# A change to a kernel

A Trainium2 kernel in Tile for eight cores. Each change is traced through the code before it is run; then its result is given, and at the end why.

## The inputs

From the reference program:

~~~python
kernel_name = 'mk_cond_resid_d4_seqx_r2_b9a6c9'
~~~

The reference program's inputs, by name, type and shape, before any split over the cores:

~~~text
x: bfloat16 [128, 128, 2048]
cond_128: bfloat16 [128, 128]
fside_S_0: bfloat16 [128]
L0_cond_weight: bfloat16 [128, 32, 9]
L0_cond_c_weight: bfloat16 [128, 128]
L1_cond_W0: bfloat16 [128, 128]
L1_cond_b0: bfloat16 [128]
L1_cond_W1: bfloat16 [128, 128]
L1_cond_b1: bfloat16 [128]
L1_cond_W2: bfloat16 [128, 8]
L1_cond_b2: bfloat16 [8]
L1_cond_weight: bfloat16 [8, 128, 128, 1]
L1_cond_bias_k: bfloat16 [8, 128]
L2_cond_W0: bfloat16 [128, 128]
L2_cond_b0: bfloat16 [128]
L2_cond_W1: bfloat16 [128, 128]
L2_cond_b1: bfloat16 [128]
L2_cond_W2: bfloat16 [128, 8]
L2_cond_b2: bfloat16 [8]
L2_cond_weight: bfloat16 [8, 128, 128, 1]
L2_cond_bias_k: bfloat16 [8, 128]
L3_cond_weight: bfloat16 [128, 32, 9]
L3_cond_c_weight: bfloat16 [128, 128]
~~~

## The kernel

This version passes the check below.

~~~python
from contextlib import ExitStack
from concourse import bass, mybir
from concourse.libnrt import ArmIdentity, get_dma_mask_from_physical
from concourse.masks import make_identity
NB = 18
NSLOT = 4
NRING = 9
NARMS = 128
L = 2048
H = L // 4
BF = mybir.dt.bfloat16
F32 = mybir.dt.float32
ACTF = mybir.ActivationFunctionType
ALU = mybir.AluOpType
AX = mybir.AxisListType
ET = mybir.EngineType
def input_shard_spec():
    return {}
def _routes():
    arms = [ArmIdentity(k, n=NARMS) for k in range(NARMS)]
    return {a.logical: a for a in arms}
def kernel(tc, ins, outs):
    nc = tc.nc
    out = outs[0]
    x = ins["x"]
    with ExitStack() as es:
        pool = es.enter_context(tc.tile_pool(name="keep", bufs=1))
        pbig = es.enter_context(tc.tile_pool(name="pbig", bufs=6, space=bass.MemoryType.PSUM))
        psml = es.enter_context(tc.tile_pool(name="psml", bufs=2, space=bass.MemoryType.PSUM))
        def ps_small(shape, dt, name):
            return psml.tile(shape, dt, name=name, tag="psml")
        def pbig_tile(name, shape=(128, H), dt=F32):
            return pbig.tile(list(shape), dt, name=name, tag="pbig")
        def sb(name, shape, dt=BF, tag=None):
            return pool.tile(shape, dt, name=name, tag=tag or name)
        def pair(name, shape, dt=BF):
            return [sb(f"{name}{i}", shape, dt) for i in range(2)]
        rbuf = sb("rbuf", [128, NSLOT, 7, L])
        o_ring = [sb(f"o{i}", [128, L]) for i in range(NRING)]
        xn = pair("xn", [128, L])
        X_t = pair("X", [128, 4, 514])
        P_t = pair("P", [128, 4, 514])
        y_t = pair("y", [128, 4, H])
        acc_t = pair("acc", [128, 128], F32)
        m0_t = pair("m0", [128, 128])
        m1_t = pair("m1", [128, 128])
        MT_t = pair("MT", [128, 128])
        bm_t = pair("bm", [128, 4], F32)
        ident = sb("ident", [128, 128])
        cond = sb("cond", [128, 128])
        W0 = pair("W0", [128, 128])
        W1 = pair("W1", [128, 128])
        W2 = sb("W2", [128, 2, 8])
        brow = sb("brow", [1, 5, 128])
        b2row = sb("b2row", [1, 2, 8])
        bk = sb("bk", [8, 2, 128])
        wn = pair("wn", [128, 32, 9])
        wp = pair("wp", [128, 16, 32])
        cw = pair("cw", [128, 128])
        wk = pair("wk", [128, 8, 128])
        w2T = sb("w2T", [128, 8, 128])
        Wt = pair("Wt", [128, 12, 128])
        onesb = sb("onesb", [1, 128])
        warm = sb("warm", [1, 8], F32)
        S = sb("S", [128, 4, 32])
        G = sb("G", [128, 4], F32)
        condT = sb("condT", [128, NB])
        bias = sb("bias", [128, 2, NB], F32)
        ex = sb("ex", [128, 2, NB, 8], F32)
        att = sb("att", [128, 2, NB, 8], F32)
        rs = sb("rs", [128, 2, NB], F32)
        bkT = sb("bkT", [128, 2, 8], F32)
        bv = sb("bv", [128, 2, NB], F32)
        b1v = sb("b1v", [128, NB])
        b2rep = sb("b2rep", [128, 4, NB], F32)
        dg = o_ring[NRING - 1][:].rearrange("p (i k c) -> p i k c", i=2, k=8)
        zeros = o_ring[0]
        ident_sq = ident[:, 0:128]
        def load_x(r, p):
            b = p * 2 + r if r < 2 else p * 16 + (r - 2)
            nc.sync.dma_start(out=xn[r % 2][:], in_=x[bass.ds(b, 1), :, :].rearrange("o c l -> (o c) l"))
        def load_wk(i):
            nc.sync.dma_start(
                out=wk[i][:],
                in_=ins[f"L{i + 1}_cond_weight"][:, :, :, :].rearrange("k o i u -> o k (i u)"),
            )
        phys = _routes()
        es.enter_context(tc.manual_schedule())
        nc.vector.memset(zeros[:, 0:128], 0.0)
        nc.scalar.dma_start(out=cond[:], in_=ins["cond_128"][:, :])
        nc.scalar.activation(warm[:], zeros[0:1, 0:8], ACTF.Gelu)
        for i, ln in ((0, "L0"), (1, "L3")):
            nc.sync.dma_start(out=wn[i][:], in_=ins[f"{ln}_cond_weight"][:, :, :])
        pid_sp = nc.sync.partition_id()
        for i in (0, 1):
            nc.scalar.dma_start(out=W0[i][:], in_=ins[f"L{i + 1}_cond_W0"][:, :])
        for i in (0, 1):
            nc.scalar.dma_start(out=W1[i][:], in_=ins[f"L{i + 1}_cond_W1"][:, :])
        load_x(0, pid_sp)
        for i in (0, 1):
            nc.scalar.dma_start(out=W2[:, i, :], in_=ins[f"L{i + 1}_cond_W2"][:, :])
        for i, ln in ((0, "L0"), (1, "L3")):
            nc.scalar.dma_start(out=cw[i][:], in_=ins[f"{ln}_cond_c_weight"][:, :])
        for i in (0, 1):
            nc.sync.dma_start(out=b2row[:, i, :], in_=ins[f"L{i + 1}_cond_b2"][:].unsqueeze(0))
        load_wk(0)
        load_wk(1)
        for i in (0, 1):
            nc.gpsimd.dma_start(out=brow[:, i, :], in_=ins[f"L{i + 1}_cond_b0"][:].unsqueeze(0))
        make_identity(nc, ident_sq)
        nc.gpsimd.dma_start(out=brow[:, 4, :], in_=ins["fside_S_0"][:].unsqueeze(0))
        for i in (0, 1):
            nc.gpsimd.dma_start(out=brow[:, 2 + i, :], in_=ins[f"L{i + 1}_cond_b1"][:].unsqueeze(0))
        for i in (0, 1):
            nc.gpsimd.dma_start(out=bk[:, i, :], in_=ins[f"L{i + 1}_cond_bias_k"][:, :])
        nc.vector.memset(onesb[:], 1.0)
        for P in X_t + P_t:
            nc.vector.memset(P[:, :, 0:1], 0.0)
            nc.vector.memset(P[:, :, 513:514], 0.0)
        for w in wp:
            nc.vector.memset(w[:, 0:3, :], 0.0)
            nc.vector.memset(w[:, 12:16, :], 0.0)
        nc.vector.memset(G[:], 0.0)
        for g in range(4):
            nc.vector.memset(G[32 * g : 32 * g + 32, g : g + 1], 1.0)
        pid = nc.partition_id()
        load_x(1, pid_sp)
        def warm_pe(n):
            pz = ps_small([128, 128], F32, "pz")
            for _ in range(n):
                nc.tensor.matmul(pz[:], lhsT=zeros[:, 0:128], rhs=zeros[:, 0:128], start=True, stop=True)
        def evac(eng, o, i, b=None):
            if eng == "A":
                if b is None:
                    nc.scalar.copy(o, i)
                else:
                    nc.scalar.activation(o, i, ACTF.Identity, bias=b)
            elif b is None:
                nc.vector.tensor_copy(o, i)
            else:
                nc.vector.tensor_scalar(o, i, b, None, op0=ALU.add)
        def wp_fill(i, eng):
            eng.tensor_copy(wp[i][:, 3:12, :], wn[i][:].rearrange("p c t -> p t c"))
            eng.tensor_tensor(wp[i][:, 7, :], wp[i][:, 7, :], S[:, 0, :], op=ALU.add)
        def conv_weights(i, engs):
            for a in range(0, 12, 4):
                pw = pbig_tile("pw", (128, 4, 128), BF)
                for b in range(4):
                    nc.tensor.transpose(
                        pw[:, b, :],
                        wp[i][:, a + b : a + b + 4, :].rearrange("p t c -> p (t c)"),
                        ident_sq,
                    )
                evac(engs[a // 4], Wt[i][:, a : a + 4, :], pw[:])
        def conv_bias():
            pc = ps_small([128, 2, 128], BF, "pc")
            for i in (0, 1):
                nc.tensor.transpose(pc[:, i, :], cw[i][:], ident_sq)
            cwT = sb("cwT", [128, 2, 128])
            nc.vector.tensor_copy(cwT[:], pc[:])
            pb = ps_small([128, 2, NB], F32, "pb")
            for i in (0, 1):
                nc.tensor.matmul(pb[:, i, :], lhsT=cwT[:, i, :], rhs=condT[:], start=True, stop=False)
                nc.tensor.matmul(
                    pb[:, i, :], lhsT=brow[:, 4, :], rhs=onesb[:, 0:NB], start=False, stop=True
                )
            nc.vector.tensor_copy(bias[:], pb[:])
        def mlp(W, rhs, rows, h):
            ph = ps_small([128, 2, NB], F32, "ph")
            for i in (0, 1):
                nc.tensor.matmul(ph[:, i, :], lhsT=W[i][:], rhs=rhs(i), start=True, stop=False)
                nc.tensor.matmul(
                    ph[:, i, :], lhsT=brow[:, rows + i, :], rhs=onesb[:, 0:NB], start=False, stop=True
                )
            nc.scalar.activation(h[:], ph[:], ACTF.Gelu)
        def logits(r0, n):
            lg = ps_small([128, 2, n, 8], F32, "lg")
            direct = n == 1
            for i in (0, 1):
                for r in range(n):
                    if direct:
                        nc.tensor.matmul(
                            lg[:, i, r, :], lhsT=onesb[:], rhs=b2row[:, i, :], start=True, stop=False
                        )
                    nc.tensor.matmul(
                        lg[:, i, r, :],
                        lhsT=h2[:, i, r0 + r : r0 + r + 1].broadcast_to([128, 128]),
                        rhs=W2[:, i, :],
                        start=not direct,
                        stop=True,
                    )
            return lg
        def shifted_logits(src, r0, n):
            mx = sb(f"mx{r0}", [128, 2, n], F32)
            d = sb(f"d{r0}", [128, 2, n, 8], F32) if n == 1 else src
            nc.vector.tensor_reduce(mx[:], src[:], axis=AX.X, op=ALU.max)
            nc.vector.tensor_tensor(
                d[:], src[:], mx[:].unsqueeze(3).broadcast_to([128, 2, n, 8]), op=ALU.subtract
            )
            return d
        def normalise(r0, n):
            rr = slice(r0, r0 + n)
            mx = sb(f"sm{r0}", [128, 2, n], F32)
            nc.vector.tensor_reduce(mx[:], ex[:, :, rr, :], axis=AX.X, op=ALU.add)
            nc.vector.reciprocal(rs[:, :, rr], mx[:])
        def attention(r0, n):
            rr = slice(r0, r0 + n)
            nc.vector.tensor_tensor(
                att[:, :, rr, :],
                ex[:, :, rr, :],
                rs[:, :, rr].unsqueeze(3).broadcast_to([128, 2, n, 8]),
                op=ALU.mult,
            )
        def mix_bias(r0, n):
            rr = slice(r0, r0 + n)
            pr = sb(f"pr{r0}", [128, 2, n, 8], F32, tag=f"d{r0}")
            nc.vector.tensor_tensor(
                pr[:], att[:, :, rr, :], bkT[:].unsqueeze(2).broadcast_to([128, 2, n, 8]), op=ALU.mult
            )
            nc.vector.tensor_reduce(bv[:, :, rr], pr[:], axis=AX.X, op=ALU.add)
            nc.vector.tensor_copy(b1v[:, rr], bv[:, 0, rr])
            gb = sb(f"gb{r0}", [128, 4, n])
            nc.vector.tensor_tensor(
                gb[:],
                G[:].unsqueeze(2).broadcast_to([128, 4, n]),
                bv[:, 1, rr].unsqueeze(1).broadcast_to([128, 4, n]),
                op=ALU.mult,
            )
            return gb
        def mix_bias_mm(gb, r0, n):
            rr = slice(r0, r0 + n)
            p4 = ps_small([128, 4, n], F32, "p4")
            nc.tensor.matmul(p4[:], lhsT=S[:].rearrange("p a b -> p (a b)"), rhs=gb[:], start=True, stop=True)
            nc.vector.tensor_copy(b2rep[:, :, rr], p4[:])
        def mats_mm(r):
            m0, m1, MT, bm = m0_t[r % 2], m1_t[r % 2], MT_t[r % 2], bm_t[r % 2]
            pm = ps_small([128, 132], F32, "pm")
            nc.tensor.matmul(pm[:, 0:128], lhsT=m0[:, 0:128], rhs=m1[:], start=True, stop=True)
            for g in range(4):
                for j in range(4):
                    nc.tensor.matmul(
                        pm[32 * j : 32 * j + 32, 128 + g : 129 + g],
                        lhsT=m1[:, 32 * g : 32 * g + 32],
                        rhs=b1v[:, r : r + 1],
                        start=True,
                        stop=True,
                    )
            nc.scalar.copy(MT[:], pm[:, 0:128])
            nc.vector.tensor_tensor(bm[:], pm[:, 128:132], b2rep[:, :, r], op=ALU.add)
        def stt_ops(r):
            ops = []
            for k in range(8):
                for i, w in ((0, wk[0]), (1, w2T)):
                    m = (m0_t, m1_t)[i][r % 2][:, 0:128]
                    acc = acc_t[i]
                    def op(i=i, k=k, w=w, m=m, acc=acc):
                        nc.vector.scalar_tensor_tensor(
                            m if k == 7 else acc[:],
                            w[:, k, :],
                            att[:, i, r, k : k + 1],
                            ident_sq if k == 0 else acc[:],
                            op0=ALU.mult,
                            op1=ALU.add,
                        )
                    ops.append(op)
            return ops
        queue = []
        def pop(n):
            for _ in range(min(n, len(queue))):
                queue.pop(0)()
        def poly_g(r, g, eng):
            ps = pbig_tile("psx")
            xv = xn[r % 2][:].rearrange("p (m j) -> p j m", j=4)
            for j in range(4):
                nc.tensor.matmul(
                    ps[32 * j : 32 * j + 32, :],
                    lhsT=ident[:, 32 * g : 32 * g + 32],
                    rhs=xv[:, j, :],
                    start=True,
                    stop=True,
                )
            evac(eng, X_t[r % 2][:, g, 1:513], ps[:])
        def conv_jp(i, r, jp, eng, lo=0, hi=H):
            src = (X_t, P_t)[i][r % 2]
            if i == 0:
                dst = y_t[r % 2][:, jp, lo:hi]
            else:
                dst = o_ring[r % NRING][:].rearrange("p (m j) -> p m j", j=4)[:, lo:hi, jp]
            ps = pbig_tile("psc")
            for s in range(3):
                for g in range(4):
                    nc.tensor.matmul(
                        ps[32 * g : 32 * g + 32, 0 : hi - lo],
                        lhsT=Wt[i][:, 4 * s - jp + 3, 32 * g : 32 * g + 32],
                        rhs=src[:, g, s + lo : s + hi],
                        start=s == 0,
                        stop=s == 2,
                    )
            evac(eng, dst, ps[:, 0 : hi - lo], bias[:, i, r : r + 1])
        def mix_g(r, g, eng, lo=0, hi=H):
            y, MT, bm = y_t[r % 2], MT_t[r % 2], bm_t[r % 2]
            ps = pbig_tile("psm")
            for j in range(4):
                nc.tensor.matmul(
                    ps[32 * j : 32 * j + 32, 0 : hi - lo],
                    lhsT=MT[:, 32 * g : 32 * g + 32],
                    rhs=y[:, j, lo:hi],
                    start=True,
                    stop=True,
                )
            evac(eng, P_t[r % 2][:, g, 1 + lo : 1 + hi], ps[:, 0 : hi - lo], bm[:, g : g + 1])
        def body(r, hi, poly_ahead=True, bias_late=False):
            for g in range(4):
                mix_g(r, g, "ADAA"[g])
                if g == 1:
                    pop(4)
            if r + 1 < hi:
                for jp in range(4):
                    conv_jp(0, r + 1, jp, "ADAA"[jp])
                    if jp == 1:
                        pop(4)
            if r + 2 < hi and poly_ahead:
                for g in range(4):
                    poly_g(r + 2, g, "ADAA"[g])
                    if g == 1:
                        pop(4)
                if r + 4 < hi:
                    load_x(r + 4, pid)
            for jp in range(4):
                conv_jp(1, r, jp, "ADAA"[jp])
                if jp == 1:
                    pop(16)
                    if bias_late:
                        mix_bias_mm(gb2, 2, NB - 2)
                    if r + 1 < hi:
                        mats_mm(r + 1)
            if r + 2 < hi:
                queue.extend(stt_ops(r + 2))
        warm_pe(14)
        for g in range(4):
            q = slice(32 * g, 32 * g + 32)
            nc.vector.tensor_copy(S[q, :, :], ident[q, q].unsqueeze(1).broadcast_to([32, 4, 32]))
        pt = ps_small([128, 128], BF, "pt")
        nc.tensor.transpose(pt[:], cond[:], ident_sq)
        nc.vector.tensor_copy(condT[:, 0:2], pt[:, bass.ds(pid * 2, 2)])
        nc.vector.tensor_copy(condT[:, 2:NB], pt[:, bass.ds(pid * 16, 16)])
        wp_fill(0, nc.vector)
        wp_fill(1, nc.vector)
        warm_pe(5)
        h1 = sb("h1", [128, 2, NB])
        h2 = sb("h2", [128, 2, NB])
        mlp(W0, lambda i: condT[:], 0, h1)
        conv_weights(0, "ADA")
        conv_weights(1, "DAD")
        poly_g(0, 0, "A")
        mlp(W1, lambda i: h1[:, i, :], 2, h2)
        nc.scalar.activation(warm[:], onesb[:, 0:8], ACTF.Exp)
        conv_bias()
        poly_g(0, 1, "D")
        poly_g(0, 2, "D")
        lg = logits(0, 1)
        d0 = shifted_logits(lg, 0, 1)
        nc.scalar.activation(ex[:, :, 0:1, :], d0[:], ACTF.Exp)
        poly_g(0, 3, "D")
        halves = [(i, k) for i in (0, 1) for k in range(8)]
        for i, k in halves[:10]:
            nc.vector.tensor_scalar(dg[:, i, k, :], ident_sq, ex[:, i, 0, k : k + 1], None, op0=ALU.mult)
        for i, k in halves[10:]:
            nc.scalar.activation(dg[:, i, k, :], ident_sq, ACTF.Copy, scale=ex[:, i, 0, k : k + 1])
        conv_jp(0, 0, 0, "A")
        normalise(0, 1)
        attention(0, 1)
        pk = ps_small([128, 2, 8], BF, "pk")
        for i in (0, 1):
            nc.tensor.transpose(pk[:, i, :], bk[:, i, :], ident[0:8, 0:8])
        nc.vector.tensor_copy(bkT[:], pk[:])
        gb0 = mix_bias(0, 1)
        conv_jp(0, 0, 1, "A")
        pa = ps_small([128, 256], F32, "pa")
        for k in range(8):
            nc.tensor.matmul(pa[:, 0:128], lhsT=dg[:, 0, k, :], rhs=wk[0][:, k, :], start=k == 0, stop=k == 7)
        conv_jp(0, 0, 2, "D")
        for k in range(8):
            nc.tensor.matmul(pa[:, 128:256], lhsT=wk[1][:, k, :], rhs=dg[:, 1, k, :], start=k == 0, stop=k == 7)
        conv_jp(0, 0, 3, "A")
        for i, m in ((0, m0_t[0]), (1, m1_t[0])):
            nc.vector.scalar_tensor_tensor(
                m[:, 0:128],
                pa[:, 128 * i : 128 * i + 128],
                rs[:, i, 0:1],
                ident_sq,
                op0=ALU.mult,
                op1=ALU.add,
            )
        mix_bias_mm(gb0, 0, 1)
        mats_mm(0)
        mid, edge = H // 2, H // 2 + 16
        for g in range(4):
            mix_g(0, g, "ADAD"[g], 0, edge)
        for g in range(4):
            mix_g(0, g, "ADAD"[g], edge, H)
        for jp in range(4):
            conv_jp(1, 0, jp, "ADAD"[jp], 0, mid)
        lg = logits(1, 1)
        d1 = shifted_logits(lg, 1, 1)
        for jp in range(4):
            conv_jp(1, 0, jp, "ADAD"[jp], mid, H)
        nc.scalar.activation(ex[:, :, 1:2, :], d1[:], ACTF.Exp)
        normalise(1, 1)
        attention(1, 1)
        gb1 = mix_bias(1, 1)
        for a in (0, 4):
            pw = pbig_tile("pw2", (128, 4, 128), BF)
            for b in range(4):
                nc.tensor.transpose(pw[:, b, :], wk[1][:, a + b, :], ident_sq)
            evac("AD"[a // 4], w2T[:, a : a + 4, :], pw[:])
        queue.extend(stt_ops(1))
        for g in range(4):
            poly_g(1, g, "AADA"[g])
        pop(8)
        for jp in range(4):
            conv_jp(0, 1, jp, "AAAD"[jp])
        lg = logits(2, NB - 2)
        pb2 = ps_small([128, 2, 8], F32, "pb2")
        nc.tensor.matmul(pb2[:], lhsT=onesb[:], rhs=b2row[:], start=True, stop=True)
        b2all = sb("b2all", [128, 2, 8], F32)
        nc.vector.tensor_copy(b2all[:], pb2[:])
        d2 = sb("d2", [128, 2, NB - 2, 8], F32)
        nc.vector.tensor_tensor(
            d2[:], lg[:], b2all[:].unsqueeze(2).broadcast_to([128, 2, NB - 2, 8]), op=ALU.add
        )
        pop(8)
        mix_bias_mm(gb1, 1, 1)
        mats_mm(1)
        load_x(2, pid)
        for g in range(4):
            poly_g(2, g, "AADA"[g])
        shifted_logits(d2, 2, NB - 2)
        nc.scalar.activation(ex[:, :, 2:NB, :], d2[:], ACTF.Exp)
        normalise(2, NB - 2)
        attention(2, NB - 2)
        gb2 = mix_bias(2, NB - 2)
        queue.extend(stt_ops(2))
        with tc.collective(replica_groups=[list(range(8))], shared_outs=[rbuf[:]], sems=2 * NSLOT + 3) as cc:
            recv, credit, done = cc.sems[:NSLOT], cc.sems[NSLOT : 2 * NSLOT], cc.sems[2 * NSLOT]
            piece = cc.sems[2 * NSLOT + 1 :]
            cols = [slice(0, L // 2), slice(L // 2, L)]
            def exchange(lo, hi):
                for arm in tc.SwitchCoreId(engines=[ET.Pool, ET.SP], n=NARMS):
                    rank = arm.logical % 8
                    base = arm.logical - rank
                    root = phys[base]
                    if rank != 0:
                        mask = get_dma_mask_from_physical(int(arm), int(root))
                        for r in range(lo, hi):
                            s = r % NSLOT
                            if r >= NSLOT:
                                cc.wait_inc(credit[s], 1, block_collective=True)
                            for c, sem in zip(cols, piece) if r == 0 else [(slice(0, L), recv[s])]:
                                cc.remote_dma(
                                    rbuf[:, s, rank - 1, c],
                                    o_ring[r % NRING][:, c],
                                    remote_sem=sem,
                                    pid=root.pa.pnc,
                                    routing_id=root.pa.rid,
                                    dma_engine_mask=mask,
                                )
                        continue
                    peers = [phys[base + p] for p in range(1, 8)]
                    tot = sum(bin(get_dma_mask_from_physical(int(q), int(arm))).count("1") for q in peers)
                    sent = 0
                    for r in range(lo, hi):
                        s = r % NSLOT
                        for c, sem in zip(cols, piece) if r == 0 else [(slice(0, L), recv[s])]:
                            if r < 2:
                                nc.sync.dma_start(out=out[r, :, c], in_=o_ring[r][:, c])
                            cc.wait_inc(sem, tot, acquire=[rbuf[:, s, :, c]])
                            for p in range(1, 8):
                                b = 2 * p + r if r < 2 else 16 * p + r - 2
                                nc.sync.dma_start(out=out[b, :, c], in_=rbuf[:, s, p - 1, c])
                        if r + NSLOT < NB:
                            for p, q in enumerate(peers):
                                m = get_dma_mask_from_physical(int(arm), int(q))
                                cc.remote_sem_update(
                                    credit[s],
                                    pid=q.pa.pnc,
                                    routing_id=q.pa.rid,
                                    dma_engine_mask=m & -m,
                                    release=[rbuf[:, s, p, :]],
                                    local_sem=done,
                                )
                                sent += 1
                    if sent:
                        cc.wait_inc(done, sent, block_collective=True)
            cut = NRING
            body(1, NB, poly_ahead=False, bias_late=True)
            with tc.If(pid > 0):
                load_x(3, pid)
                load_x(4, pid)
                for g in range(4):
                    poly_g(3, g, "ADAD"[g])
                load_x(5, pid)
                for r in range(2, cut):
                    body(r, NB)
            exchange(0, cut)
            with tc.If(pid > 0):
                for r in range(cut, NB):
                    body(r, NB)
            exchange(cut, NB)
~~~

## The check

Each version is built for the chip and then run in the instruction-level simulator with its race detector on. The run must end, and the outputs must be finite and agree with the reference within bounds. A version can fail by a data race, a semaphore race, a deadlock, NaN or inf, wrong values, a read of memory that it has not written, or a refusal by the build. The simulator fills memory that was never written with NaN and refuses most reads of bytes that still belong to an earlier tile. Tile gives a tile its slot at its first write; tiles of one tag take their slots in the order in which the code first writes them, while other ready work may be reordered; a deadlock over slots is found when the kernel is built. The race detector takes semaphore waits and drains, with what follows from them, as order. Queue order serves between TensorE's matmuls and transposes, except in the row-tile case below; on another engine it does not order a compute instruction's write after an earlier compute instruction's read, whatever the distance. It also counts as data races, when nothing orders them, two engines on one PSUM bank and 32-partition quadrant, reads included; two matmuls from different row tiles of one tiling mode into one bank and quadrant; and two Pool instructions in which different Q7 cores both read or both write the same 16 partitions, the cores being counted from each operand's start partition. A wait on an engine's compute instruction covers its earlier compute instructions. Most reads of SBUF or PSUM bytes last written under another tensor's name are refused, padding included.

## Change 1, to the kernel above

~~~diff
--- before.py
+++ after.py
@@ -89,42 +89,42 @@
         nc.vector.memset(zeros[:, 0:128], 0.0)
         nc.scalar.dma_start(out=cond[:], in_=ins["cond_128"][:, :])
         nc.scalar.activation(warm[:], zeros[0:1, 0:8], ACTF.Gelu)
+        nc.sync.dma_start(out=wn[0][:], in_=ins["L0_cond_weight"][:, :, :])
+        pid_sp = nc.sync.partition_id()
+        for i in (0, 1):
+            nc.scalar.dma_start(out=W0[i][:], in_=ins[f"L{i + 1}_cond_W0"][:, :])
+        for i in (0, 1):
+            nc.scalar.dma_start(out=W1[i][:], in_=ins[f"L{i + 1}_cond_W1"][:, :])
+        for i in (0, 1):
+            nc.scalar.dma_start(out=W2[:, i, :], in_=ins[f"L{i + 1}_cond_W2"][:, :])
+        load_x(0, pid_sp)
         for i, ln in ((0, "L0"), (1, "L3")):
-            nc.sync.dma_start(out=wn[i][:], in_=ins[f"{ln}_cond_weight"][:, :, :])
-        pid_sp = nc.sync.partition_id()
-        for i in (0, 1):
-            nc.scalar.dma_start(out=W0[i][:], in_=ins[f"L{i + 1}_cond_W0"][:, :])
-        for i in (0, 1):
-            nc.scalar.dma_start(out=W1[i][:], in_=ins[f"L{i + 1}_cond_W1"][:, :])
-        load_x(0, pid_sp)
-        for i in (0, 1):
-            nc.scalar.dma_start(out=W2[:, i, :], in_=ins[f"L{i + 1}_cond_W2"][:, :])
-        for i, ln in ((0, "L0"), (1, "L3")):
-            nc.scalar.dma_start(out=cw[i][:], in_=ins[f"{ln}_cond_c_weight"][:, :])
-        for i in (0, 1):
-            nc.sync.dma_start(out=b2row[:, i, :], in_=ins[f"L{i + 1}_cond_b2"][:].unsqueeze(0))
+            nc.sync.dma_start(out=cw[i][:], in_=ins[f"{ln}_cond_c_weight"][:, :])
         load_wk(0)
         load_wk(1)
+        load_x(1, pid_sp)
+        make_identity(nc, ident_sq)
         for i in (0, 1):
             nc.gpsimd.dma_start(out=brow[:, i, :], in_=ins[f"L{i + 1}_cond_b0"][:].unsqueeze(0))
-        make_identity(nc, ident_sq)
+        for i in (0, 1):
+            nc.gpsimd.dma_start(out=brow[:, 2 + i, :], in_=ins[f"L{i + 1}_cond_b1"][:].unsqueeze(0))
+        for i in (0, 1):
+            nc.gpsimd.dma_start(out=b2row[:, i, :], in_=ins[f"L{i + 1}_cond_b2"][:].unsqueeze(0))
         nc.gpsimd.dma_start(out=brow[:, 4, :], in_=ins["fside_S_0"][:].unsqueeze(0))
-        for i in (0, 1):
-            nc.gpsimd.dma_start(out=brow[:, 2 + i, :], in_=ins[f"L{i + 1}_cond_b1"][:].unsqueeze(0))
+        nc.gpsimd.dma_start(out=wn[1][:], in_=ins["L3_cond_weight"][:, :, :])
         for i in (0, 1):
             nc.gpsimd.dma_start(out=bk[:, i, :], in_=ins[f"L{i + 1}_cond_bias_k"][:, :])
+        pid_v = nc.vector.partition_id()
         nc.vector.memset(onesb[:], 1.0)
+        for w in wp:
+            nc.vector.memset(w[:, 0:3, :], 0.0)
+            nc.vector.memset(w[:, 12:16, :], 0.0)
         for P in X_t + P_t:
             nc.vector.memset(P[:, :, 0:1], 0.0)
             nc.vector.memset(P[:, :, 513:514], 0.0)
-        for w in wp:
-            nc.vector.memset(w[:, 0:3, :], 0.0)
-            nc.vector.memset(w[:, 12:16, :], 0.0)
         nc.vector.memset(G[:], 0.0)
         for g in range(4):
             nc.vector.memset(G[32 * g : 32 * g + 32, g : g + 1], 1.0)
-        pid = nc.partition_id()
-        load_x(1, pid_sp)
         def warm_pe(n):
             pz = ps_small([128, 128], F32, "pz")
             for _ in range(n):
@@ -175,7 +175,7 @@
             nc.scalar.activation(h[:], ph[:], ACTF.Gelu)
         def logits(r0, n):
             lg = ps_small([128, 2, n, 8], F32, "lg")
-            direct = n == 1
+            direct = n == 2
             for i in (0, 1):
                 for r in range(n):
                     if direct:
@@ -192,7 +192,7 @@
             return lg
         def shifted_logits(src, r0, n):
             mx = sb(f"mx{r0}", [128, 2, n], F32)
-            d = sb(f"d{r0}", [128, 2, n, 8], F32) if n == 1 else src
+            d = sb(f"d{r0}", [128, 2, n, 8], F32) if n == 2 else src
             nc.vector.tensor_reduce(mx[:], src[:], axis=AX.X, op=ALU.max)
             nc.vector.tensor_tensor(
                 d[:], src[:], mx[:].unsqueeze(3).broadcast_to([128, 2, n, 8]), op=ALU.subtract
@@ -336,53 +336,73 @@
                         mats_mm(r + 1)
             if r + 2 < hi:
                 queue.extend(stt_ops(r + 2))
-        warm_pe(14)
+        warm_pe(16)
         for g in range(4):
             q = slice(32 * g, 32 * g + 32)
             nc.vector.tensor_copy(S[q, :, :], ident[q, q].unsqueeze(1).broadcast_to([32, 4, 32]))
+        wp_fill(0, nc.vector)
         pt = ps_small([128, 128], BF, "pt")
         nc.tensor.transpose(pt[:], cond[:], ident_sq)
-        nc.vector.tensor_copy(condT[:, 0:2], pt[:, bass.ds(pid * 2, 2)])
-        nc.vector.tensor_copy(condT[:, 2:NB], pt[:, bass.ds(pid * 16, 16)])
-        wp_fill(0, nc.vector)
-        wp_fill(1, nc.vector)
-        warm_pe(5)
+        nc.vector.tensor_copy(condT[:, 0:2], pt[:, bass.ds(pid_v * 2, 2)])
+        nc.vector.tensor_copy(condT[:, 2:NB], pt[:, bass.ds(pid_v * 16, 16)])
+        warm_pe(3)
         h1 = sb("h1", [128, 2, NB])
         h2 = sb("h2", [128, 2, NB])
+        conv_weights(0, "DDD")
         mlp(W0, lambda i: condT[:], 0, h1)
-        conv_weights(0, "ADA")
-        conv_weights(1, "DAD")
-        poly_g(0, 0, "A")
+        warm_pe(5)
         mlp(W1, lambda i: h1[:, i, :], 2, h2)
         nc.scalar.activation(warm[:], onesb[:, 0:8], ACTF.Exp)
+        lg = logits(0, 2)
+        d0 = shifted_logits(lg, 0, 2)
+        nc.scalar.activation(ex[:, :, 0:2, :], d0[:], ACTF.Exp)
+        halves = [(i, k) for i in (0, 1) for k in range(8)]
+        def diag(sel, eng):
+            for i, k in sel:
+                e = ex[:, i, 0, k : k + 1]
+                if eng == "A":
+                    nc.scalar.activation(dg[:, i, k, :], ident_sq, ACTF.Copy, scale=e)
+                else:
+                    v = nc.vector if eng == "D" else nc.gpsimd
+                    v.tensor_scalar(dg[:, i, k, :], ident_sq, e, None, op0=ALU.mult)
+        diag(halves[0:3], "D")
+        diag(halves[13:16], "P")
+        poly_g(0, 0, "A")
+        poly_g(0, 1, "D")
+        poly_g(0, 2, "A")
+        poly_g(0, 3, "D")
+        diag(halves[3:9], "D")
+        diag(halves[9:13], "A")
+        pid = nc.partition_id()
         conv_bias()
-        poly_g(0, 1, "D")
-        poly_g(0, 2, "D")
-        lg = logits(0, 1)
-        d0 = shifted_logits(lg, 0, 1)
-        nc.scalar.activation(ex[:, :, 0:1, :], d0[:], ACTF.Exp)
-        poly_g(0, 3, "D")
-        halves = [(i, k) for i in (0, 1) for k in range(8)]
-        for i, k in halves[:10]:
-            nc.vector.tensor_scalar(dg[:, i, k, :], ident_sq, ex[:, i, 0, k : k + 1], None, op0=ALU.mult)
-        for i, k in halves[10:]:
-            nc.scalar.activation(dg[:, i, k, :], ident_sq, ACTF.Copy, scale=ex[:, i, 0, k : k + 1])
+        wp_fill(1, nc.gpsimd)
         conv_jp(0, 0, 0, "A")
-        normalise(0, 1)
-        attention(0, 1)
+        normalise(0, 2)
+        m1acc = acc_t[0]
+        for k in range(8):
+            if k == 0:
+                nc.gpsimd.tensor_scalar(m1acc[:], wk[0][:, k, :], ex[:, 0, 1, 0:1], None, op0=ALU.mult)
+            else:
+                nc.gpsimd.scalar_tensor_tensor(
+                    m1acc[:], wk[0][:, k, :], ex[:, 0, 1, k : k + 1], m1acc[:], op0=ALU.mult, op1=ALU.add
+                )
+        nc.gpsimd.scalar_tensor_tensor(
+            m0_t[1][:, 0:128], m1acc[:], rs[:, 0, 1:2], ident_sq, op0=ALU.mult, op1=ALU.add
+        )
+        attention(0, 2)
         pk = ps_small([128, 2, 8], BF, "pk")
         for i in (0, 1):
             nc.tensor.transpose(pk[:, i, :], bk[:, i, :], ident[0:8, 0:8])
         nc.vector.tensor_copy(bkT[:], pk[:])
-        gb0 = mix_bias(0, 1)
+        gb0 = mix_bias(0, 2)
         conv_jp(0, 0, 1, "A")
         pa = ps_small([128, 256], F32, "pa")
         for k in range(8):
             nc.tensor.matmul(pa[:, 0:128], lhsT=dg[:, 0, k, :], rhs=wk[0][:, k, :], start=k == 0, stop=k == 7)
         conv_jp(0, 0, 2, "D")
+        conv_jp(0, 0, 3, "A")
         for k in range(8):
             nc.tensor.matmul(pa[:, 128:256], lhsT=wk[1][:, k, :], rhs=dg[:, 1, k, :], start=k == 0, stop=k == 7)
-        conv_jp(0, 0, 3, "A")
         for i, m in ((0, m0_t[0]), (1, m1_t[0])):
             nc.vector.scalar_tensor_tensor(
                 m[:, 0:128],
@@ -392,34 +412,33 @@
                 op0=ALU.mult,
                 op1=ALU.add,
             )
-        mix_bias_mm(gb0, 0, 1)
+        mix_bias_mm(gb0, 0, 2)
         mats_mm(0)
+        conv_weights(1, "DAD")
         mid, edge = H // 2, H // 2 + 16
         for g in range(4):
             mix_g(0, g, "ADAD"[g], 0, edge)
+        for jp in range(4):
+            conv_jp(1, 0, jp, "ADAD"[jp], 0, mid)
         for g in range(4):
             mix_g(0, g, "ADAD"[g], edge, H)
-        for jp in range(4):
-            conv_jp(1, 0, jp, "ADAD"[jp], 0, mid)
-        lg = logits(1, 1)
-        d1 = shifted_logits(lg, 1, 1)
-        for jp in range(4):
-            conv_jp(1, 0, jp, "ADAD"[jp], mid, H)
-        nc.scalar.activation(ex[:, :, 1:2, :], d1[:], ACTF.Exp)
-        normalise(1, 1)
-        attention(1, 1)
-        gb1 = mix_bias(1, 1)
         for a in (0, 4):
             pw = pbig_tile("pw2", (128, 4, 128), BF)
             for b in range(4):
                 nc.tensor.transpose(pw[:, b, :], wk[1][:, a + b, :], ident_sq)
             evac("AD"[a // 4], w2T[:, a : a + 4, :], pw[:])
-        queue.extend(stt_ops(1))
+        for jp in range(4):
+            conv_jp(1, 0, jp, "ADAD"[jp], mid, H)
+        load_x(2, pid)
+        queue.extend(stt_ops(1)[1::2])
         for g in range(4):
-            poly_g(1, g, "AADA"[g])
+            poly_g(1, g, "ADAA"[g])
         pop(8)
         for jp in range(4):
-            conv_jp(0, 1, jp, "AAAD"[jp])
+            conv_jp(0, 1, jp, "AADA"[jp])
+        mats_mm(1)
+        for g in range(4):
+            poly_g(2, g, "ADAD"[g])
         lg = logits(2, NB - 2)
         pb2 = ps_small([128, 2, 8], F32, "pb2")
         nc.tensor.matmul(pb2[:], lhsT=onesb[:], rhs=b2row[:], start=True, stop=True)
@@ -429,22 +448,23 @@
         nc.vector.tensor_tensor(
             d2[:], lg[:], b2all[:].unsqueeze(2).broadcast_to([128, 2, NB - 2, 8]), op=ALU.add
         )
-        pop(8)
-        mix_bias_mm(gb1, 1, 1)
-        mats_mm(1)
-        load_x(2, pid)
-        for g in range(4):
-            poly_g(2, g, "AADA"[g])
         shifted_logits(d2, 2, NB - 2)
         nc.scalar.activation(ex[:, :, 2:NB, :], d2[:], ACTF.Exp)
         normalise(2, NB - 2)
         attention(2, NB - 2)
         gb2 = mix_bias(2, NB - 2)
         queue.extend(stt_ops(2))
-        with tc.collective(replica_groups=[list(range(8))], shared_outs=[rbuf[:]], sems=2 * NSLOT + 3) as cc:
-            recv, credit, done = cc.sems[:NSLOT], cc.sems[NSLOT : 2 * NSLOT], cc.sems[2 * NSLOT]
-            piece = cc.sems[2 * NSLOT + 1 :]
+        nsem = 7 * NSLOT + NSLOT + 1 + 7
+        with tc.collective(replica_groups=[list(range(8))], shared_outs=[rbuf[:]], sems=nsem) as cc:
+            recv = [cc.sems[7 * k : 7 * k + 7] for k in range(NSLOT)]
+            credit = cc.sems[7 * NSLOT : 8 * NSLOT]
+            done = cc.sems[8 * NSLOT]
+            early = cc.sems[8 * NSLOT + 1 :]
             cols = [slice(0, L // 2), slice(L // 2, L)]
+            def parts(r):
+                if r == 0:
+                    return [(cols[0], early), (cols[1], recv[0])]
+                return [(slice(0, L), recv[r % NSLOT])]
             def exchange(lo, hi):
                 for arm in tc.SwitchCoreId(engines=[ET.Pool, ET.SP], n=NARMS):
                     rank = arm.logical % 8
@@ -456,27 +476,27 @@
                             s = r % NSLOT
                             if r >= NSLOT:
                                 cc.wait_inc(credit[s], 1, block_collective=True)
-                            for c, sem in zip(cols, piece) if r == 0 else [(slice(0, L), recv[s])]:
+                            for c, sems in parts(r):
                                 cc.remote_dma(
                                     rbuf[:, s, rank - 1, c],
                                     o_ring[r % NRING][:, c],
-                                    remote_sem=sem,
+                                    remote_sem=sems[rank - 1],
                                     pid=root.pa.pnc,
                                     routing_id=root.pa.rid,
                                     dma_engine_mask=mask,
                                 )
                         continue
                     peers = [phys[base + p] for p in range(1, 8)]
-                    tot = sum(bin(get_dma_mask_from_physical(int(q), int(arm))).count("1") for q in peers)
+                    incs = [bin(get_dma_mask_from_physical(int(q), int(arm))).count("1") for q in peers]
                     sent = 0
                     for r in range(lo, hi):
                         s = r % NSLOT
-                        for c, sem in zip(cols, piece) if r == 0 else [(slice(0, L), recv[s])]:
+                        for c, sems in parts(r):
                             if r < 2:
                                 nc.sync.dma_start(out=out[r, :, c], in_=o_ring[r][:, c])
-                            cc.wait_inc(sem, tot, acquire=[rbuf[:, s, :, c]])
                             for p in range(1, 8):
                                 b = 2 * p + r if r < 2 else 16 * p + r - 2
+                                cc.wait_inc(sems[p - 1], incs[p - 1], acquire=[rbuf[:, s, p - 1, c]])
                                 nc.sync.dma_start(out=out[b, :, c], in_=rbuf[:, s, p - 1, c])
                         if r + NSLOT < NB:
                             for p, q in enumerate(peers):
~~~

### Trace

**Step 1. The hunks, in order.**
- Prologue: DMAs change queue. `cw` goes to sync, `b2row` and `wn[1]` to gpsimd, `load_x(1, pid_sp)` moves earlier; `pid_v` is new; memsets are reordered.
- `logits`, `shifted_logits`: `n == 1` becomes `n == 2`.
- Set-up: rows 0 and 1 share logits, exp, `normalise`, `attention` and `mix_bias`. `diag` splits `dg` over DVE, ACT and Pool. `wp_fill(1, nc.gpsimd)` is new. A Pool chain builds `m0_t[1]` through `acc_t[0]`. `pid` is read later.
- Row 0 and 1 code: halves reordered, `conv_weights(1)` later, queue takes `stt_ops(1)[1::2]`, the `gb1` block is removed.
- Collective: 40 semaphores, one per peer and slot plus `early`; waits per peer.

**Step 2. Is every prologue buffer still written before use?** `W0`, `W1`, `W2`, `cw`, `wk`, `brow` rows 0 to 4, `b2row`, `bk`, `wn[0]`, `wn[1]` and `xn[0:2]` each keep one write ahead of all readers. No DMA moved to sync casts: `cw` is BF as before, and sync already loaded BF tiles such as `wn` and `xn`. `pid_v` is a vector register and is used only in the two vector copies of `pt`. `pid` is defined before `load_x(2, pid)`, its first use. The dependencies between queues come from Tile's tracking, not from queue order.

**Step 3. The two-row logits.** `lg` is [128,2,2,8], 32 fp32, one bank. For each (i,r), `onesb` times `b2row` has `start=True`, then the `h2` matmul has `start=False`. The first clears bits over the whole bank; does that hurt (0,0) when (0,1) starts? The Trainium skill's PSUM page says bits are cleared, not data, and (0,0) is complete by then. The groups run one after another, so nothing is lost. `d0` is [128,2,2,8], its exp fills `ex[:, :, 0:2, :]`. For n = 16, `direct` is false, each matmul starts its own group, and `d` is `src`, that is `d2` in SBUF. The bias there is still added by `b2all`.

**Step 4. Shapes for two rows.** `normalise(0, 2)` writes `rs[:, :, 0:2]`, `attention` writes `att` rows 0 and 1. `pr0` has tag `d0` and the same shape [128,2,2,8]; its slot is taken after `d0` was read by the exp, and `pr0` is written whole before its reduce. `bkT` is copied from `pk` before `mix_bias(0, 2)`. `gb0` is [128,4,2], `p4` is [128,4,2], `b2rep[:, :, 0:2]` and `b1v[:, 0:2]` are filled. So the removed `gb1` path leaves nothing unwritten for `mats_mm(1)`.

**Step 5. `dg`.** Three on DVE (0 to 2), 13 to 15 on Pool, 3 to 8 on DVE, 9 to 12 on ACT: all sixteen, once each. Pool reads `ident_sq` and `ex` in SBUF, no PSUM. The scalar is `ex[:, i, 0, k]`, unnormalised, and the later step multiplies by `rs[:, i, 0:1]`, as before. The pieces are disjoint columns of `o_ring[8]`, first rewritten at r = 8.

**Step 6. The Pool chain.** k = 0 writes `m1acc` whole, k = 1 to 7 add in place in F32, then `m0_t[1] = m1acc * rs[:, 0, 1:2] + ident`. That equals the old sum of `att * wk` plus identity. `normalise(0, 2)` precedes it in the code. Are the in-place steps a race between Q7 cores? Every operand starts at partition 0, so core k meets its own 16 partitions throughout. Is `scalar_tensor_tensor` legal on Pool? All operands are SBUF, and the scalar is fp32 [128,1]. The Trainium skill does not say whether Pool has this instruction; this stays the unclosed risk.

**Step 7. `acc_t[0]` and the queue.** `stt_ops` alternates i = 0, 1, so `[1::2]` gives eight i = 1 operations, on `acc_t[1]`, reading `w2T` and `att` row 1. `w2T` is filled on both halves before the append. `pop(8)` empties the queue ahead of `mats_mm(1)`, with `m1_t[1]` written at k = 7. `stt_ops(2)` next uses `acc_t[0]`, tracked against the Pool read. The old count of 16 for row 1 is now 8 here plus the Pool half.

**Step 8. `wp_fill(1, nc.gpsimd)`.** It reads `wn[1]`, loaded by a gpsimd DMA, and `S`, written on DVE before; its memsets of rows 0:3 and 12:16 come earlier. `conv_weights(1)` follows it and precedes the first `conv_jp(1, ...)`. `conv_weights(0)` and `conv_bias` precede `conv_jp(0, 0, 0)`.

**Step 9. Halves of row 0.** The first `mix_g` writes P columns 1 to 272. `conv_jp(1, 0, .., 0, 256)` reads columns up to 257 at s = 2, with column 0 memset. The second `mix_g` supplies 273 to 512 before the second half. Moving the first conv between them is covered.

**Step 10. PSUM slots.** Tag `psml` has two. `lg` at n = 16 and `pb2` live together, and `d2` reads `lg` before another is written; `pa` is alone across the convs. `pm` of `mats_mm(1)` is evacuated before. `pbig` tiles are each evacuated at once. No cycle shows.

**Step 11. Is an `xn` or `X_t` overwritten too soon?** `load_x(2)` writes `xn[0]` after all four `poly_g(0)`; `poly_g(2)` writes `X_t[0]` after `conv_jp(0, 0)`. `xn[1]` is reloaded only after `poly_g(1)`.

**Step 12. Semaphore indices.** nsem = 28 + 4 + 1 + 7 = 40. `recv[3]` is 21:28, credit 28:32, `done` 32, `early` 33:40. Rank 7 uses index 6. Forty fits the 256 a core has, though the builder's share is not printed.

**Step 13. Can another increment meet a wait?** Peer p at r = 0 raises `early[p-1]` by its mask count, then `recv[0][p-1]`. The root waits `incs[p-1]` from the same mask pair on each. At r = 4 `recv[0][p-1]` is raised again, but the sender first waits `credit[0]`, sent after the root's r = 0 waits. Slot 1 goes r = 1, 5, 9 in the same way, and slots 2 and 3 likewise with their own rows; r = 17 uses slot 1 after the credit for r = 13. The wait acquires `rbuf[:, s, p - 1, c]`, exactly what the next DMA reads, and the release covers that peer's slice after both halves. One sender per semaphore is stricter than the old sum.

**Step 14. Weighing.** No printed line gives a race, an unwritten read or a wrong value. The riskiest new access is the Pool chain on `acc_t[0]` and `m0_t[1]`, closed in order by `normalise(0, 2)` before it and by tracked reads in `mats_mm(1)`. Reuse of `recv[0]` is closed by `cc.wait_inc(credit[s], 1, ...)`. A refusal of `scalar_tensor_tensor` on Pool is the leading alternative. The forecast is a pass.

Verdict before the run: it passes the check (chance of passing: 75 in 100).

### Result

The version was refused by the build.

~~~text
ValueError: I-381: Engine Pool is invalid for TensorScalarPtr instruction. Must be DVE. A scalar_tensor_tensor runs only on the Vector engine (DVE), and the compiler refuses the program. Use nc.vector.scalar_tensor_tensor
~~~

## Trying a fix

Step 6 left this open: I-381 refuses TensorScalarPtr on Pool, which is the form of both `nc.gpsimd.scalar_tensor_tensor` calls, at k = 1 to 7 and for `m0_t[1]`. Pool needs separate multiplies and adds. `acc_t[1]`, idle until the first `pop(8)`, can hold the F32 products without new SBUF space.

~~~diff
--- before.py
+++ after.py
@@ -379,15 +379,12 @@
         conv_jp(0, 0, 0, "A")
         normalise(0, 2)
-        m1acc = acc_t[0]
+        m1acc, m1prod = acc_t
         for k in range(8):
-            if k == 0:
-                nc.gpsimd.tensor_scalar(m1acc[:], wk[0][:, k, :], ex[:, 0, 1, 0:1], None, op0=ALU.mult)
-            else:
-                nc.gpsimd.scalar_tensor_tensor(
-                    m1acc[:], wk[0][:, k, :], ex[:, 0, 1, k : k + 1], m1acc[:], op0=ALU.mult, op1=ALU.add
-                )
-        nc.gpsimd.scalar_tensor_tensor(
-            m0_t[1][:, 0:128], m1acc[:], rs[:, 0, 1:2], ident_sq, op0=ALU.mult, op1=ALU.add
-        )
+            t = m1acc if k == 0 else m1prod
+            nc.gpsimd.tensor_scalar(t[:], wk[0][:, k, :], ex[:, 0, 1, k : k + 1], None, op0=ALU.mult)
+            if k > 0:
+                nc.gpsimd.tensor_tensor(m1acc[:], m1acc[:], m1prod[:], op=ALU.add)
+        nc.gpsimd.tensor_scalar(m1prod[:], m1acc[:], rs[:, 0, 1:2], None, op0=ALU.mult)
+        nc.gpsimd.tensor_tensor(m0_t[1][:, 0:128], m1prod[:], ident_sq, op=ALU.add)
         attention(0, 2)
         pk = ps_small([128, 2, 8], BF, "pk")
~~~

No `scalar_tensor_tensor` remains on Pool, and the sum keeps its F32 value. Every operand starts at partition 0, and Tile orders the vector writes of `acc_t[1]` after the Pool reads. The new risks are that Pool `tensor_scalar` with a [128,1] operand meets the same refusal, in `diag` too, and that the F32 plus BF add is refused. The 40 semaphores and the per-peer waits have not run yet. A pass is more likely than not. Chance of passing: 77 in 100.

The patched version passed the check.

The run confirms that the build accepts `tensor_scalar` and `tensor_tensor` on Pool, with F32 and BF inputs mixed; the patched version was not run on a chip. The patch cures the fault and keeps the row 1 chain on Pool. It gives up the fused form, 17 Pool instructions for 9, and the first vector write of `acc_t[1]` now waits for the chain. The last scale and identity add could instead go to `nc.vector`.

## Why change 1 failed

The deciding rule is the build's own, given in its message: "A scalar_tensor_tensor runs only on the Vector engine (DVE)". Before the change, every such call stood on `nc.vector`, in `stt_ops` and in the step that fills `m0_t[0]` and `m1_t[0]`, so the rule was never broken.

On a chip. The build refuses this version, so no program exists and nothing reaches a chip.

The trace in hindsight. Step 6 asked "Is `scalar_tensor_tensor` legal on Pool?", answered with operand facts ("All operands are SBUF, and the scalar is fp32 [128,1]"), and left the risk unclosed. Step 14 named the refusal as the leading alternative and still forecast a pass, which the verdict put at 75 in 100. Legal memory and dtype do not show that an engine has the instruction.

The printed code gave only a hint, its use of `nc.vector` for this instruction throughout. Step 10 is loose: "`pbig` tiles are each evacuated at once" describes code order, not completion. Step 3 states its skill page correctly, and the count of 40 in step 12 holds. The run of the patched version showed no second fault.

To carry over. When a change moves arithmetic from `nc.vector` to `nc.gpsimd`, check each instruction by name against the engines that accept it: a `scalar_tensor_tensor` on Pool is refused by the build, while `tensor_tensor` and `tensor_scalar` on Pool built here.
